# Vision transformer block: patch embedding, rotary attention and quantised feed-forward network

A Trainium2 kernel in raw Bass, and a series of changes to it. Each change is traced through the code, then its result is given.

The kernel runs three software pipelines in turn: a patch and query/key phase over 19 token tiles, an attention phase over 32 image pairs, and a feed-forward phase over the 19 tiles again. In each, `steps` unrolls the first and last steps and runs the middle as a `Fori` of two steps per trip, so that buffers with index `u` alternate. The tensor engine multiplies and transposes into fixed PSUM banks, the vector and scalar engines evacuate and normalise, GpSimd computes inverse roots and adds offsets, and the sync engine loads and stores. Nothing but semaphores orders the engines: as a rule a producer increments once per tile, a consumer of tile t waits for t + 1, and `war` makes a producer wait until a buffer's earlier tile has been consumed.

## The inputs

The reference program's inputs, by name, type and shape:

~~~text
x: float32 [64, 3, 96, 96]
L0_tok_cls_token: float32 [1, 1, 256]
L0_tok_cls_pos_embedding: float32 [1, 1, 256]
L0_tok_ln1_g: float32 [768]
L0_tok_ln1_b: float32 [768]
L0_tok_W: float32 [768, 256]
L0_tok_bias: float32 [256]
L0_tok_ln2_g: float32 [256]
L0_tok_ln2_b: float32 [256]
L0_attn_Wqkv: float32 [256, 768]
L0_attn_bqkv: float32 [768]
L0_attn_Wout: float32 [256, 256]
L0_attn_bout: float32 [256]
L0_ffn_W1: float32 [1024, 256]
L0_ffn_b1: float32 [1024]
L0_ffn_W2: float32 [256, 1024]
L0_ffn_b2: float32 [256]
~~~

## The kernel

This version passes the check below. Parts that the changes do not touch are left out, as marked.

~~~python
from contextlib import ExitStack
import numpy as np
import concourse.bass as bass
from concourse import mybir
ALU = mybir.AluOpType
ACT = mybir.ActivationFunctionType
AX = mybir.AxisListType
F32 = mybir.dt.float32
BF16 = mybir.dt.bfloat16
B, CH, IMG, PS = 64, 3, 96, 16
HP = IMG // PS
TOK = HP * HP + 1
D = 256
NH, HD = 16, 16
F = 1024
PD = CH * PS * PS
KP = PD // 128
NT = B * TOK // 128
RL = B * TOK - 128 * NT
COLS = B * TOK
NP = B // 2
PW = 2 * TOK
K3 = 3 * TOK
SPAN = 64 + TOK
V3 = 3 * TOK
VW = HD + 1
HG = 6
EPS = 1e-5
MAGIC = 12582912.0
QB = 127.0
NW = F * D
def head_order():
    return [4 * r + 2 * c + e for c in range(2) for r in range(4) for e in range(2)]
def shape_constants():
# ... lines 35 to 48 left out
    for r in range(K3):
        if r % TOK:
            y, x = divmod(r % TOK - 1, HP)
            ax, ay = np.float32(x) * om, np.float32(y) * om
            pe[r] = np.concatenate([np.sin(ax), np.cos(ax), np.sin(ay), np.cos(ay)])
    return np.concatenate([np.eye(128), cos.reshape(128, -1), sin.reshape(128, -1), vmask, pmask, part, patch, ~patch,
                           hot, pe], 1).astype(np.float32)
NTAB = 128 + 2 * (NT + 1) * HD + NH + 2 + 3 + 2 + TOK + D
def live(t, n):
    return not isinstance(t, int) or 0 <= t < n
def steps(eng, body, first, last, end):
    for s in range(first):
        body(s, s % 2)
    with eng.Fori(first, last - 1, 2) as s:
        body(s, 0)
        body(s + 1, 1)
    for s in range(last, end):
        body(s, s % 2)
def vit_block(nc, a, out):
    with ExitStack() as ctx:
        def sb(name, shape, dt=F32):
            return ctx.enter_context(nc.sbuf_tensor(name, shape, dt))
        def sem(name):
            return ctx.enter_context(nc.semaphore(name))
        tab = sb("tab", [128, NTAB])
        o = 128
        ident = tab[:, 0:128]
        cos_o, sin_o = o, o + (NT + 1) * HD
        o += 2 * (NT + 1) * HD
        vmask_o, pmask_o, part_o = o, o + NH, o + NH + 2
        patch_o, cls_o, hot_o, pe_o = part_o + 3, part_o + 4, part_o + 5, part_o + 5 + TOK
        w_in = sb("w_in", [128, KP, D])
# ... lines 81 to 92 left out
        PE_ROWS, C_ROWS, QK_ROWS, O_ROWS = (0, D), (D, 2 * D), (2 * D, 4 * D), (4 * D, 5 * D)
# ... lines 94 to 105 left out
        def carve(region, layout):
            at, made = 0, []
            for shape, dt in layout:
                n = int(np.prod(shape)) // (2 if dt == BF16 else 1)
                part = region[:, at:at + n]
                at += n
                if dt == BF16:
                    part = part.bitcast(BF16)
                if len(shape) > 1:
                    names = "abc"[:len(shape)]
                    sizes = {k: int(z) for k, z in zip(names, shape)}
                    part = part.rearrange(f"p ({' '.join(names)}) -> p {' '.join(names)}", **sizes)
                made.append(part)
            assert at <= region.shape[1], (at, region.shape)
            return made
        wide = 5 * D
        early = qkT[0:K3, :, :].rearrange("p m c -> p (m c)")
# ... lines 123 to 126 left out
        GPX = 6 * PD
# ... lines 128 to 131 left out
        later = carve(pix[:, GPX:NT * PD], 2 * [
            ([2, PW], F32), ([2, 2, PW], F32), ([NH], F32), ([NH * TOK], F32), ([HG, 128], F32), ([2, 2, V3], F32),
            ([2, NH * VW], F32), ([NH], F32), ([D], F32),
            ([2, 128], F32), ([D], BF16), ([2, 128], BF16), ([8], F32), ([D], F32)])
        qst, kst, mx, pr, pT, vds, vbd, rec, at, aS, nq, nT, sc, ob = zip(later[:14], later[14:])
        ps = ctx.enter_context(nc.psum_tensor("ps", [128, 8, 512], F32))
        names = (
            "apart ld_tab ld_w ld_g1 ld_g2 ld_qk ld_v ld_o ld_f1 ld_f2 ld_fb ld_cls ld_b "
            "cset crow bmix bsplit b_done wg_done hot_done "
            "x_stat x_aggr x_var x_rstd x_norm x_turned x_evac y_ready pos_ready y_stat y_aggr y_var y_rstd y_mid h_ready "
            "h_stat h_aggr h_var h_rstd h_norm h_turned h_stage h_canvas qk_ready qk_rot qk_sum qk_turned qk_canvas "
            "w_abs w_tot w_sc w_rc w_q w_done "
            "a_init a_stage s_ready s_max s_sub s_exp p_turned bank5 p5_evac p_evac v_evac v_turned v_block "
            "o_ready o_rec o_norm o_canvas "
            "g_stage z_ready r_sum r_stat r_aggr r_var r_rstd r_norm r_amax r_xs r_rc r_dsc r_rnd r_q r_bias n_turned "
            "n_evac f_ready f_scaled f_bias f_gelu f_amax f_xs f_rc f_dsc f_rnd f_q f_turned f_evac e_ready e_out "
            "stored0 stored1"
        ).split()
        S = {n: sem(n) for n in names}
        ld_x = [sem(f"ld_x{t}") for t in range(NT + 1)]
        def cols(canvas, t, n):
            return canvas[:, :, bass.ds(128 * t, n)]
        def spread_row(v, n, parts=128):
            return bass.AP(v.tensor, v.offset, [[0, parts], [1, n]])
        def two(name, shape, dt=F32):
            return [sb(f"{name}{u}", shape, dt) for u in range(2)]
        xn = two("xn", [128, PD])
        xT = two("xT", [128, KP, 128])
# ... lines 160 to 168 left out
        def rows(t):
            return RL if isinstance(t, int) and t == NT else 128
        def war(eng, s, t, behind=2):
            if not isinstance(t, int) or t >= behind:
                eng.wait_ge(S[s], t - behind + 1)
        def apart(eng, s, n):
            eng.wait_ge(s, n)
            eng.sem_inc(S["apart"], 1)
        ps_xT = bass.AP(ps, 0, [[4096, 128], [128, KP], [1, 128]])
        def ps_y(u):
            return ps[:, (2, 7)[u], 0:D]
        ps_pos = ps[:, 3, 0:D]
        ps_hT = ps[:, 4, 0:D].rearrange("p (k c) -> p k c", k=2)
        ps_qk = ps[:, 5, :]
        ps_qkT = ps[:, 6, :].rearrange("p (k c) -> p k c", k=4)
        ps_s = bass.AP(ps, 0, [[4096, 128], [512, 4], [TOK, 4], [1, TOK]])
        ps_pT = ps[:, 4, 0:5 * SPAN].rearrange("p (g c) -> p g c", c=SPAN)
        ps_p5 = ps[:, 5, 0:SPAN]
        ps_aT = ps[:, 5, 128:128 + 2 * SPAN].rearrange("p (m c) -> p m c", m=2)
        ps_v = ps[:, 5, 352:352 + 2 * PW].rearrange("p (m c) -> p m c", m=2)
        ps_vT = ps[:, 6, :]
        ps_w = ps[:, 6, 0:2]
        ps_o = ps[:, 7, 0:NH * VW].rearrange("p (h c) -> p h c", c=VW)
        ps_z = ps[:, 0, 0:D]
        ps_nT = ps[:, 1, 0:128].bitcast(BF16).rearrange("p (k c) -> p k c", k=2)
        def ps_f(u):
            return bass.AP(ps, 1024 + 1024 * u, [[4096, 128], [1, F]])
        ps_n2T = ps[:, 6, :].bitcast(BF16).rearrange("p (k c) -> p k c", k=8)
        ps_e = ps[:, 7, 0:D]
        FIRST, LAST = 6, NT
        A_FIRST, A_LAST = 4, NP
        F_FIRST = 8
        block = ctx.enter_context(nc.Block())
        @block.sync
        def _(sp):
            sp.dma_start(tab[:], a["table"]).then_inc(S["ld_tab"], 16)
            def load_x(t):
                n = rows(t)
                sp.dma_start(ximg[0:n, t, :], a["x"][128 * t:128 * t + n, :]).then_inc(ld_x[t], 16)
            load_x(0)
            sp.dma_start(w_in[:], a["W"].rearrange("(k p) n -> p k n", p=128)).then_inc(S["ld_w"], 16)
            load_x(1)
            load_x(2)
            sp.dma_start(w_qk[:], a["Wqk"].rearrange("(k p) n -> p k n", p=128)).then_inc(S["ld_qk"], 16)
            for t in range(3, NT + 1):
                load_x(t)
            sp.dma_start(w_v[:], a["Wv"].rearrange("(k p) n -> p k n", p=128)).then_inc(S["ld_v"], 16)
            sp.dma_start(b_v[:], a["bv"]).then_inc(S["ld_v"], 16)
            sp.dma_start(w_o[:], a["Wo"].rearrange("(k p) n -> p k n", p=128)).then_inc(S["ld_o"], 16)
            sp.wait_ge(S["x_norm"], 6)
            sp.dma_start(w1[:], a["W1"].rearrange("(k p) n -> p k n", p=128)).then_inc(S["ld_f1"], 16)
            sp.dma_start(w2[:], a["W2"].rearrange("(k p) n -> p k n", p=128)).then_inc(S["ld_f2"], 16)
            flat_out = out.rearrange("b t d -> (b t) d")
            for t in range(NT + 1):
                sp.wait_ge(S["e_out"], t + 1)
                n = rows(t)
                sp.dma_start(flat_out[128 * t:128 * t + n, :], ob[t % 2][0:n, :]).then_inc(S[f"stored{t % 2}"], 16)
            sp.wait_ge(S["stored0"], 16 * (NT // 2 + 1))
            sp.wait_ge(S["stored1"], 16 * (NT // 2))
        @block.tensor
        def _(pe):
            pe.wait_ge(S["ld_w"], 16)
            pe.wait_ge(S["ld_g1"], 32)
            for k in range(KP):
                mm = pe.matmul(ps[0:K3, 6, 0:D], bass.AP(b1n, k, [[KP, 128], [0, K3]]), w_in[:, k, :],
                               start=(k == 0), stop=(k == KP - 1))
            mm.then_inc(S["crow"], 1)
            pe.wait_ge(S["ld_tab"], 16)
# ... lines 237 to 239 left out
            def add_rows(dst, t, which, only=False):
                a0, a1 = which
                return pe.matmul(dst, hot[:, bass.ds(128 * t, rows(t))], pos_rows[:, a0:a1], start=only, stop=True)
            def turn_pixels(t, u):
                pe.wait_ge(S["x_norm"], t + 1)
                war(pe, "x_evac", t, 1)
                n = rows(t)
                for k in range(KP):
                    mm = pe.transpose(ps_xT[:, k, 0:n], xn[u][0:n, 128 * k:128 * k + 128], ident[0:n, 0:n])
                mm.then_inc(S["x_turned"], 1)
            def patch_product(t, u):
                pe.wait_ge(S["x_evac"], t + 1)
                war(pe, "y_mid", t)
                n = rows(t)
                for k in range(KP):
                    pe.matmul(ps_y(u)[0:n, :], xT[u][:, k, 0:n], w_in[:, k, :], start=(k == 0), stop=False)
                add_rows(ps_y(u)[0:n, :], t, C_ROWS).then_inc(S["y_ready"], 1)
            def position_rows(t):
                war(pe, "h_ready", t, 1)
                add_rows(ps_pos[0:rows(t), :], t, PE_ROWS, only=True).then_inc(S["pos_ready"], 1)
            def turn_h(t, u):
                pe.wait_ge(S["h_norm"], t + 1)
                war(pe, "h_canvas", t, 1)
                n = rows(t)
                for k in range(2):
                    mm = pe.transpose(ps_hT[:, k, 0:n], hn[u][0:n, 128 * k:128 * k + 128], ident[0:n, 0:n])
                mm.then_inc(S["h_turned"], 1)
            def qk_product(t, u):
                pe.wait_ge(S["h_stage"], t + 1)
                war(pe, "qk_rot", t, 1)
                n = rows(t)
                for k in range(2):
                    pe.matmul(ps_qk[0:n, :], hS[u][:, k, 0:n], w_qk[:, k, :], start=(k == 0), stop=False)
                add_rows(ps_qk[0:n, :], t, QK_ROWS).then_inc(S["qk_ready"], 1)
            def turn_qk(t, u):
                pe.wait_ge(S["qk_sum"], t + 1)
                war(pe, "qk_canvas", t, 1)
                n = rows(t)
                for k in range(4):
                    mm = pe.transpose(ps_qkT[:, k, 0:n], qr[u][0:n, 128 * k:128 * k + 128], ident[0:n, 0:n])
                mm.then_inc(S["qk_turned"], 1)
            pe.wait_ge(S["ld_qk"], 16)
            def patch_step(s, u):
# ... lines 283 to 292 left out
                if live(s - 2, NT + 1):
                    turn_h(s - 2, u)
            steps(pe, patch_step, FIRST, LAST, NT + 6)
            pe.wait_ge(S["w_abs"], 2)
            pe.matmul(ps_w, onesf[:, :], wabs[:, :], start=True, stop=True).then_inc(S["w_tot"], 1)
            pe.wait_ge(S["a_init"], 2)
            pe.wait_ge(S["ld_v"], 32)
            def scores(p, u):
                pe.wait_ge(S["a_stage"], p + 1)
                war(pe, "s_sub", p, 1)
                for c in range(2):
                    for r in range(4):
                        for i in range(2):
                            lhs = qst[u][32 * r:32 * r + 32, c, TOK * i:TOK * i + TOK]
                            rhs = kst[u][32 * r:32 * r + 32, :, c, TOK * i:TOK * i + TOK]
                            o0 = 2 * TOK * c
                            dst = ps[64 * i:64 * i + TOK, r, o0:o0 + 2 * TOK].rearrange("p (e t) -> p e t", e=2)
                            mm = pe.matmul(dst, lhs, rhs, start=True, stop=True)
                mm.then_inc(S["s_ready"], 1)
            def values(p, u):
                for m in range(2):
                    for k in range(2):
                        mm = pe.matmul(ps_v[:, m, :], w_v[:, k, 128 * m:128 * m + 128],
                                       hnT[:, k, bass.ds(PW * p, PW)], start=(k == 0), stop=(k == 1))
                return mm
            def turn_probs(p, u):
                pe.wait_ge(S["s_exp"], p + 1)
                war(pe, "p_evac", p, 1)
                for g in range(HG - 1):
                    mm = pe.transpose(ps_pT[0:V3, g, :], pr[u][0:SPAN, V3 * g:V3 * g + V3], ident[0:SPAN, 0:SPAN])
                mm.then_inc(S["p_turned"], 1)
            def turn_last_probs(p, u):
                return pe.transpose(ps_p5[0:TOK, :], pr[u][0:SPAN, V3 * (HG - 1):NH * TOK], ident[0:SPAN, 0:SPAN])
            def turn_values(p, u):
                pe.wait_ge(S["v_evac"], p + 1)
                war(pe, "v_block", p, 1)
                for i in range(2):
                    for m in range(2):
                        mm = pe.transpose(ps_vT[0:V3, D * i + 128 * m:D * i + 128 * m + 128], vds[u][:, m, i, :],
                                          ident)
                mm.then_inc(S["v_turned"], 1)
            def attend(p, u):
                pe.wait_ge(S["p_evac"], p + 1)
                pe.wait_ge(S["v_block"], p + 1)
                pe.wait_ge(S["p5_evac"], p + 1)
                war(pe, "o_norm", p, 1)
                for g in range(HG):
                    n = 3 * VW if g < HG - 1 else VW
                    k = V3 if g < HG - 1 else TOK
                    for i in range(2):
                        mm = pe.matmul(ps[64 * i:64 * i + TOK, 7, 3 * VW * g:3 * VW * g + n],
                                       pT[u][0:k, g, 64 * i:64 * i + TOK],
                                       vbd[u][0:k, i, 3 * VW * g:3 * VW * g + n], start=True, stop=True)
                mm.then_inc(S["o_ready"], 1)
            def turn_out(p, u):
                pe.wait_ge(S["o_norm"], p + 1)
                for m in range(2):
                    mm = pe.transpose(ps_aT[:, m, 0:SPAN], at[u][0:SPAN, 128 * m:128 * m + 128],
                                      ident[0:SPAN, 0:SPAN])
                return mm
            def attention_step(s, u):
                if live(s, NP):
                    scores(s, u)
                if live(s - 1, NP):
                    pe.wait_ge(S["v_evac"], s)
                    pe.wait_ge(S["s_exp"], s)
                if live(s - 2, NP):
                    pe.wait_ge(S["p5_evac"], s - 1)
                if live(s - 4, NP):
                    pe.wait_ge(S["o_canvas"], s - 3)
                if live(s, NP):
                    mm = values(s, u)
                if live(s - 1, NP):
                    mm = turn_last_probs(s - 1, 1 - u)
                if live(s - 3, NP):
                    mm = turn_out(s - 3, 1 - u)
                mm.then_inc(S["bank5"], 1)
                if live(s - 1, NP):
                    turn_probs(s - 1, 1 - u)
                    turn_values(s - 1, 1 - u)
                if live(s - 2, NP):
                    attend(s - 2, u)
            steps(pe, attention_step, A_FIRST, A_LAST, NP + 3)
            pe.wait_ge(S["ld_o"], 16)
            pe.wait_ge(S["w_done"], 2)
            def out_product(t, u):
                pe.wait_ge(S["g_stage"], t + 1)
                war(pe, "r_sum", t, 1)
                n = rows(t)
                for k in range(2):
                    pe.matmul(ps_z[0:n, :], aS[u][:, k, 0:n], w_o[:, k, :], start=(k == 0), stop=False)
                add_rows(ps_z[0:n, :], t, O_ROWS).then_inc(S["z_ready"], 1)
            def turn_n(t, u):
                pe.wait_ge(S["r_q"], t + 1)
                war(pe, "n_evac", t, 1)
                n = rows(t)
                for k in range(2):
                    mm = pe.transpose(ps_nT[:, k, 0:n], nq[u][0:n, 128 * k:128 * k + 128], identb[0:n, 0:n])
                mm.then_inc(S["n_turned"], 1)
            def up(t, u):
                pe.wait_ge(S["n_evac"], t + 1)
                war(pe, "f_scaled", t)
                n = rows(t)
                for j in range(2):
                    for k in range(2):
                        mm = pe.matmul(ps_f(u)[0:n, 512 * j:512 * j + 512], nT[u][:, k, 0:n],
                                       w1t[:, k, 512 * j:512 * j + 512], start=(k == 0), stop=(k == 1))
                mm.then_inc(S["f_ready"], 1)
            def turn_hidden(t, u):
                pe.wait_ge(S["f_q"], t + 1)
                war(pe, "f_evac", t, 1)
                n = rows(t)
                for k in range(8):
                    mm = pe.transpose(ps_n2T[:, k, 0:n], fq[u][0:n, 128 * k:128 * k + 128], identb[0:n, 0:n])
                mm.then_inc(S["f_turned"], 1)
            def down(t, u):
                pe.wait_ge(S["f_evac"], t + 1)
                war(pe, "e_out", t, 1)
                n = rows(t)
                for k in range(8):
                    mm = pe.matmul(ps_e[0:n, :], n2T[u][:, k, 0:n], w2t[:, k, :], start=(k == 0), stop=(k == 7))
                mm.then_inc(S["e_ready"], 1)
            def ffn_step(s, u):
                if live(s - 1, NT + 1):
                    out_product(s - 1, 1 - u)
                if live(s - 2, NT + 1):
                    turn_n(s - 2, u)
                if live(s - 3, NT + 1):
                    up(s - 3, 1 - u)
                if live(s - 5, NT + 1):
                    turn_hidden(s - 5, 1 - u)
                if live(s - 6, NT + 1):
                    down(s - 6, u)
            steps(pe, ffn_step, F_FIRST, LAST, NT + 7)
        @block.vector
        def _(v):
# ... lines 429 to 431 left out
            def tcol(o):
                return tab[0:K3, o:o + 1]
            v.wait_ge(S["ld_tab"], 16)
            v.wait_ge(S["ld_b"], 96)
# ... lines 436 to 462 left out
            v.tensor_tensor(w_in[:, :, :], w_in[:, :, :], g1[:, :].unsqueeze(2).to_broadcast([128, KP, D]), ALU.mult
                            ).then_inc(S["wg_done"], 1)
            v.tensor_copy(identb[:, :], ident).then_inc(S["cset"], 1)
            def pixels(t, n):
                return pix[0:n, bass.ds(PD * t, PD)]
# ... lines 468 to 478 left out
            def pixel_norm(t, u):
                v.wait_ge(S["x_rstd"], t + 1)
                war(v, "x_turned", t)
                n = rows(t)
                v.tensor_scalar(xn[u][0:n, :], pixels(t, n), mv[u][0:n, 0, 0:1], rs[u][0:n, 0:1], ALU.subtract,
                                ALU.mult).then_inc(S["x_norm"], 1)
            def y_stats(t, u):
                apart(v, S["y_ready"], t + 1)
                n = rows(t)
                v.bn_stats(st[u][0:n, 2, :], ps_y(u)[0:n, :]).then_inc(S["y_stat"], 1)
                apart(v, S["y_stat"], t + 1)
                v.bn_aggr(mv[u][0:n, 1, :], st[u][0:n, 2, :]).then_inc(S["y_aggr"], 1)
                v.wait_ge(S["y_aggr"], t + 1)
                v.tensor_scalar(rs[u][0:n, 1:2], mv[u][0:n, 1, 1:2], EPS, None, ALU.add).then_inc(S["y_var"], 1)
                v.scalar_tensor_tensor(out=ymid[u][0:n, :], in0=ps_y(u)[0:n, :], scalar=mv[u][0:n, 1, 0:1],
                                       in1=g2[0:n, :], op0=ALU.subtract, op1=ALU.mult).then_inc(S["y_mid"], 1)
# ... lines 495 to 508 left out
            def htile(t):
                return hflat[:, bass.ds(D * t, D)]
            def h_normalise(t, u):
                v.wait_ge(S["h_rstd"], t + 1)
                war(v, "h_turned", t)
                n = rows(t)
                v.tensor_scalar(hn[u][0:n, :], htile(t)[0:n], mv[u][0:n, 2, 0:1], rs[u][0:n, 2:3],
                                ALU.subtract, ALU.mult).then_inc(S["h_norm"], 1)
            def rotate(t, u):
                v.wait_ge(S["qk_ready"], t + 1)
                war(v, "qk_sum", t)
                n = rows(t)
                nh = 2 * NH
                tabc = tab[:, bass.ds(cos_o + HD * t, HD)]
                tabs = tab[:, bass.ds(sin_o + HD * t, HD)]
# ... lines 524 to 531 left out
            def patch_step(s, u):
                if isinstance(s, int) and s == FIRST - 1:
                    for t in range(FIRST, LAST):
                        v.wait_ge(ld_x[t], 16)
                if live(s - 2, NT + 1):
# ... lines 537 to 545 left out
                if live(s - 2, NT + 1):
                    h_normalise(s - 2, u)
            steps(v, patch_step, FIRST, LAST, NT + 5)
            v.wait_ge(S["qk_canvas"], NT + 1)
            v.wait_ge(S["h_canvas"], NT + 1)
            v.memset(ps[:, 0:4, :], 1.0)
            v.memset(ps[:, 7, :], 1.0)
            for u in range(2):
                v.tensor_copy(vbd[u][:, :, :].rearrange("p i (h c) -> p i h c", c=VW)[:, :, :, HD],
                              tab[:, vmask_o:vmask_o + NH].unsqueeze(1).to_broadcast([128, 2, NH])
                              ).then_inc(S["a_init"], 1)
            v.wait_ge(S["w_tot"], 1)
            v.tensor_scalar(wsc[:, :], ps_w, 1.0 / NW, EPS, ALU.mult, ALU.max).then_inc(S["w_sc"], 1)
# ... lines 559 to 568 left out
            def soften(p, u):
                v.wait_ge(S["s_ready"], p + 1)
                v.tensor_reduce(mx[u][:, :].rearrange("p (r h) -> p r h", r=4), ps_s, AX.X, ALU.max
                                ).then_inc(S["s_max"], 1)
                v.wait_ge(S["s_max"], p + 1)
                war(v, "p_turned", p)
                v.tensor_tensor(pr[u][:, :].rearrange("p (r h t) -> p r h t", r=4, h=4), ps_s,
                                mx[u][:, :].rearrange("p (r h) -> p r h", r=4).unsqueeze(3)
                                .to_broadcast([128, 4, 4, TOK]), ALU.subtract).then_inc(S["s_sub"], 1)
            def place_values(p, u):
                v.wait_ge(S["v_turned"], p + 1)
                war(v, "o_ready", p)
                m = tab[0:V3, vmask_o:vmask_o + NH]
                v.tensor_tensor(vbd[u][0:V3, :, :].rearrange("p i (h c) -> p i h c", c=VW)[:, :, :, 0:HD],
                                ps_vT[0:V3, :].rearrange("p (i h c) -> p i h c", i=2, c=HD),
                                bass.AP(m.tensor, m.offset, [[NTAB, V3], [0, 2], [1, NH], [0, HD]]), ALU.mult
                                ).then_inc(S["v_block"], 1)
            def normalise(p, u):
                v.wait_ge(S["o_ready"], p + 1)
                v.reciprocal(rec[u][:, :].unsqueeze(2), ps_o[:, :, HD:VW]).then_inc(S["o_rec"], 1)
                v.wait_ge(S["o_rec"], p + 1)
                if not isinstance(p, int) or p >= 2:
                    v.wait_ge(S["bank5"], p + 2)
                v.tensor_tensor(at[u][:, :].rearrange("p (h c) -> p h c", c=HD), ps_o[:, :, 0:HD],
                                rec[u][:, :].unsqueeze(2).to_broadcast([128, NH, HD]), ALU.mult
                                ).then_inc(S["o_norm"], 1)
            def attention_step(s, u):
                if live(s, NP):
                    soften(s, u)
                if live(s - 1, NP):
                    place_values(s - 1, 1 - u)
                if live(s - 2, NP):
                    normalise(s - 2, u)
            steps(v, attention_step, A_FIRST, A_LAST, NP + 2)
            v.wait_ge(S["ld_fb"], 32)
            def residual(t, u):
                v.wait_ge(S["z_ready"], t + 1)
                n = rows(t)
                v.tensor_tensor(htile(t)[0:n], ps_z[0:n, :], htile(t)[0:n], ALU.add).then_inc(S["r_sum"], 1)
                apart(v, S["r_sum"], t + 1)
                v.bn_stats(st[u][0:n, 0, :], htile(t)[0:n]).then_inc(S["r_stat"], 1)
                apart(v, S["r_stat"], t + 1)
                v.bn_aggr(mv[u][0:n, 3, :], st[u][0:n, 0, :]).then_inc(S["r_aggr"], 1)
                v.wait_ge(S["r_aggr"], t + 1)
                v.tensor_scalar(rs[u][0:n, 3:4], mv[u][0:n, 3, 1:2], EPS, None, ALU.add).then_inc(S["r_var"], 1)
            def quantise(t, u):
                v.wait_ge(S["r_rstd"], t + 1)
                n = rows(t)
                v.tensor_scalar(hn[u][0:n, :], htile(t)[0:n], mv[u][0:n, 3, 0:1], rs[u][0:n, 3:4],
                                ALU.subtract, ALU.mult).then_inc(S["r_norm"], 1)
                v.wait_ge(S["r_norm"], t + 1)
                war(v, "f_scaled", t)
                scales(hn[u][0:n, :], u, n, 0, t, "r")
                v.tensor_scalar(hn[u][0:n, :], hn[u][0:n, :], sc[u][0:n, 2:3], MAGIC, ALU.mult, ALU.add
                                ).then_inc(S["r_rnd"], 1)
                v.wait_ge(S["r_rnd"], t + 1)
                war(v, "n_turned", t)
                v.tensor_scalar(nq[u][0:n, :], hn[u][0:n, :], -MAGIC, None, ALU.add).then_inc(S["r_q"], 1)
            def scales(src, u, n, i, t, x):
                c = 4 * i
                v.tensor_reduce(sc[u][0:n, c:c + 1], src, AX.X, ALU.max, apply_absolute_value=True).then_inc(S[f"{x}_amax"], 1)
                v.wait_ge(S[f"{x}_amax"], t + 1)
                v.tensor_scalar(sc[u][0:n, c + 1:c + 2], sc[u][0:n, c:c + 1], EPS, 1.0 / QB, ALU.max, ALU.mult
                                ).then_inc(S[f"{x}_xs"], 1)
                v.wait_ge(S[f"{x}_xs"], t + 1)
                v.reciprocal(sc[u][0:n, c + 2:c + 3], sc[u][0:n, c + 1:c + 2]).then_inc(S[f"{x}_rc"], 1)
                v.tensor_scalar(sc[u][0:n, c + 3:c + 4], sc[u][0:n, c + 1:c + 2], wsc[0:n, i:i + 1], None, ALU.mult
                                ).then_inc(S[f"{x}_dsc"], 1)
                v.wait_ge(S[f"{x}_rc"], t + 1)
            def quantise_hidden(t, u):
                v.wait_ge(S["f_gelu"], t + 1)
                n = rows(t)
                scales(hd[u][0:n, :], u, n, 1, t, "f")
                v.tensor_scalar(hd[u][0:n, :], hd[u][0:n, :], sc[u][0:n, 6:7], MAGIC, ALU.mult, ALU.add
                                ).then_inc(S["f_rnd"], 1)
                v.wait_ge(S["f_rnd"], t + 1)
                war(v, "f_turned", t)
                v.tensor_scalar(fq[u][0:n, :], hd[u][0:n, :], -MAGIC, None, ALU.add).then_inc(S["f_q"], 1)
            def finish(t, u):
                v.wait_ge(S["e_ready"], t + 1)
                v.wait_ge(S["r_bias"], t + 1)
                v.wait_ge(S["f_dsc"], t + 1)
                if not isinstance(t, int) or t >= 2:
                    v.wait_ge(S[f"stored{u}"], 8 * (t - u))
                n = rows(t)
                v.scalar_tensor_tensor(out=ob[u][0:n, :], in0=ps_e[0:n, :], scalar=sc[u][0:n, 7:8],
                                       in1=htile(t)[0:n], op0=ALU.mult, op1=ALU.add).then_inc(S["e_out"], 1)
            def ffn_step(s, u):
                if live(s - 1, NT + 1):
                    residual(s - 1, 1 - u)
                if live(s - 6, NT + 1):
                    finish(s - 6, u)
                if live(s - 4, NT + 1):
                    quantise_hidden(s - 4, u)
                if live(s - 1, NT + 1):
                    quantise(s - 1, 1 - u)
            steps(v, ffn_step, F_FIRST, LAST, NT + 7)
        @block.scalar
        def _(act):
# ... lines 668 to 682 left out
            def pixels_out(t, u):
                act.wait_ge(S["x_turned"], t + 1)
                war(act, "y_ready", t)
                n = rows(t)
                act.activation(xT[u][:, :, 0:n], ps_xT[:, :, 0:n], ACT.Copy).then_inc(S["x_evac"], 1)
            def h_out(t, u):
                act.wait_ge(S["h_turned"], t + 1)
                war(act, "qk_ready", t)
                n = rows(t)
                src = ps_hT
                act.activation(hS[u][:, :, 0:n], src[:, :, 0:n], ACT.Copy).then_inc(S["h_stage"], 1)
                to_canvas(hnT, src, t, "h_canvas")
            def to_canvas(canvas, src, t, done):
                n = rows(t)
                act.activation(cols(canvas, t, n), src[:, :, 0:n], ACT.Copy).then_inc(S[done], 1)
            def qk_out(t, u):
                act.wait_ge(S["qk_turned"], t + 1)
                to_canvas(qkT, ps_qkT, t, "qk_canvas")
            def patch_step(s, u):
                if live(s - 5, NT + 1):
                    qk_out(s - 5, 1 - u)
                if live(s, NT + 1):
                    pixels_out(s, u)
                if live(s - 2, NT + 1):
                    h_out(s - 2, u)
            steps(act, patch_step, FIRST, LAST, NT + 6)
            act.wait_ge(S["ld_f1"], 16)
            act.activation(w1t[:, :, :], w1[:, :, :], ACT.Abs, accum_out=wabs[:, 0:1]).then_inc(S["w_abs"], 1)
            act.wait_ge(S["ld_f2"], 16)
            act.activation(w2t[:, :, :], w2[:, :, :], ACT.Abs, accum_out=wabs[:, 1:2]).then_inc(S["w_abs"], 1)
            act.wait_ge(S["ld_v"], 32)
            def values_out(p, u):
                war(act, "v_turned", p)
                for m in range(2):
                    src = ps_v[:, m, :]
                    src = bass.AP(src.tensor, src.offset, [[4096, 128], [TOK, 2], [0, 3], [1, TOK]])
                    ins = act.activation(vds[u][:, m, :, :].rearrange("p i (r t) -> p i r t", r=3), src, ACT.Identity,
                                         bias=b_v[:, m:m + 1])
                ins.then_inc(S["v_evac"], 1)
            def last_probs_out(p, u):
                war(act, "o_ready", p)
                act.activation(pT[u][0:TOK, HG - 1, 0:SPAN], ps_p5[0:TOK, :], ACT.Copy).then_inc(S["p5_evac"], 1)
            def probs_out(p, u):
                act.wait_ge(S["p_turned"], p + 1)
                act.activation(pT[u][0:V3, 0:HG - 1, 0:SPAN], ps_pT[0:V3], ACT.Copy).then_inc(S["p_evac"], 1)
            def exponentials(p, u):
                act.wait_ge(S["s_sub"], p + 1)
                act.activation(pr[u][:, :], pr[u][:, :], ACT.Exp, scale=HD ** -0.5).then_inc(S["s_exp"], 1)
            def attended_out(p, u):
                dst = qkT[:, 0:2, bass.ds(PW * p, PW)].rearrange("p m (i t) -> p m i t", i=2)
                src = bass.AP(ps, 5 * 512 + 128, [[4096, 128], [SPAN, 2], [64, 2], [1, TOK]])
                act.activation(dst, src, ACT.Copy).then_inc(S["o_canvas"], 1)
            def attention_step(s, u):
                act.wait_ge(S["bank5"], s + 1)
                if live(s, NP):
                    values_out(s, u)
                if live(s - 1, NP):
                    last_probs_out(s - 1, 1 - u)
                if live(s - 3, NP):
                    attended_out(s - 3, 1 - u)
                if live(s - 1, NP):
                    probs_out(s - 1, 1 - u)
                if live(s, NP):
                    exponentials(s, u)
            steps(act, attention_step, A_FIRST, A_LAST, NP + 3)
            act.preload_act_table(ACT.Gelu)
            def n_out(t, u):
                act.wait_ge(S["n_turned"], t + 1)
                war(act, "f_ready", t)
                n = rows(t)
                act.activation(nT[u][:, :, 0:n], ps_nT[:, :, 0:n], ACT.Copy).then_inc(S["n_evac"], 1)
            def hidden_scaled(t, u):
                act.wait_ge(S["f_ready"], t + 1)
                act.wait_ge(S["r_dsc"], t + 1)
                war(act, "f_q", t)
                n = rows(t)
                act.activation(hd[u][0:n, :], ps_f(u)[0:n, :], ACT.Copy, scale=sc[u][0:n, 3:4]
                               ).then_inc(S["f_scaled"], 1)
            def gelu(t, u):
                act.wait_ge(S["f_bias"], t + 1)
                n = rows(t)
                act.activation(hd[u][0:n, :], hd[u][0:n, :], ACT.Gelu).then_inc(S["f_gelu"], 1)
            def hidden_out(t, u):
                act.wait_ge(S["f_turned"], t + 1)
                war(act, "e_ready", t)
                n = rows(t)
                act.activation(n2T[u][:, :, 0:n], ps_n2T[:, :, 0:n], ACT.Copy).then_inc(S["f_evac"], 1)
            def ffn_step(s, u):
                if live(s - 2, NT + 1):
                    n_out(s - 2, u)
                if live(s - 4, NT + 1):
                    gelu(s - 4, u)
                if live(s - 3, NT + 1):
                    hidden_scaled(s - 3, 1 - u)
                if live(s - 5, NT + 1):
                    hidden_out(s - 5, 1 - u)
            steps(act, ffn_step, F_FIRST, LAST, NT + 6)
        @block.gpsimd
        def _(pool):
            pool.wait_ge(S["cset"], 1)
            def inverse_root(i, t, u, ready, done):
                pool.wait_ge(S[ready], t + 1)
                n = rows(t)
                pool.tensor_tensor(rs[u][0:n, i:i + 1], rs[u][0:n, i:i + 1], nhalf[0:n, :], ALU.pow
                                   ).then_inc(S[done], 1)
            def add_rotated(t, u):
                pool.wait_ge(S["qk_rot"], t + 1)
                war(pool, "qk_turned", t)
                n = rows(t)
                pool.tensor_tensor(qr[u][0:n, :], qa[u][0:n, :], qb[u][0:n, :], ALU.add).then_inc(S["qk_sum"], 1)
            def patch_step(s, u):
                if live(s - 2, NT + 1):
                    inverse_root(1, s - 2, u, "y_var", "y_rstd")
                if live(s, NT + 1):
                    inverse_root(0, s, u, "x_var", "x_rstd")
                if live(s - 2, NT + 1):
                    inverse_root(2, s - 2, u, "h_var", "h_rstd")
                if live(s - 4, NT + 1):
                    add_rotated(s - 4, u)
            steps(pool, patch_step, FIRST, LAST, NT + 5)
            pool.wait_ge(S["qk_canvas"], NT + 1)
            def stage_pair(p, u):
                war(pool, "s_ready", p)
                pool.tensor_tensor(qst[u][:, :, :], qkT[:, 0:2, bass.ds(PW * p, PW)],
                                   bass.AP(ones_c, 0, [[1, 128], [0, 2], [0, PW]]), ALU.mult)
                kc = qkT[:, 2:4, bass.ds(PW * p, PW)]
                m = tab[:, pmask_o:pmask_o + 2]
                for e in range(2):
                    ins = pool.tensor_tensor(kst[u][:, e, :, :], kc,
                                             bass.AP(m.tensor, m.offset + e, [[NTAB, 128], [0, 2], [0, PW]]), ALU.mult)
                ins.then_inc(S["a_stage"], 1)
            def stage_step(s, u):
                if live(s, NP):
                    stage_pair(s, u)
            steps(pool, stage_step, A_FIRST, A_LAST, NP)
            pool.wait_ge(S["o_canvas"], NP)
            pool.wait_ge(S["ld_fb"], 32)
            def gather(t, u):
                war(pool, "z_ready", t)
                n = rows(t)
                pool.tensor_tensor(aS[u][:, :, 0:n], qkT[:, 0:2, bass.ds(128 * t, n)],
                                   bass.AP(ones_c, 0, [[1, 128], [0, 2], [0, n]]), ALU.mult
                                   ).then_inc(S["g_stage"], 1)
            def add_down_offset(t, u):
                pool.wait_ge(S["r_norm"], t + 1)
                n = rows(t)
                ht = h[:, :, :].rearrange("p t d -> p (t d)")[:, bass.ds(D * t, D)][0:n]
                pool.tensor_tensor(ht, ht, fb2[0:n, :], ALU.add).then_inc(S["r_bias"], 1)
            def add_up_offset(t, u):
                pool.wait_ge(S["f_scaled"], t + 1)
                n = rows(t)
                pool.tensor_tensor(hd[u][0:n, :], hd[u][0:n, :], fb1[0:n, :], ALU.add).then_inc(S["f_bias"], 1)
            def ffn_step(s, u):
                if live(s - 1, NT + 1):
                    inverse_root(3, s - 1, 1 - u, "r_var", "r_rstd")
                if live(s, NT + 1):
                    gather(s, u)
                if live(s - 3, NT + 1):
                    add_up_offset(s - 3, 1 - u)
                if live(s - 1, NT + 1):
                    add_down_offset(s - 1, 1 - u)
            steps(pool, ffn_step, F_FIRST, LAST, NT + 4)
_IN = (("x", (B * TOK, PD)), ("table", (128, NTAB)), ("W", (PD, D)),
       ("ln1_g", (128, KP)), ("ln1_b", (128, KP)), ("bias", (D,)), ("ln2_g", (D,)), ("ln2_b", (D,)),
       ("cls_token", (D,)), ("cls_pos", (D,)), ("Wqk", (D, 2 * D)), ("Wv", (D, D)), ("bqk", (2 * D,)), ("bv", (128, 2)),
       ("Wo", (D, D)), ("bout", (D,)), ("W1", (D, F)), ("b1", (F,)), ("W2", (F, D)), ("b2", (D,)))
def kernel(x, L0_tok_cls_token, L0_tok_cls_pos_embedding, L0_tok_ln1_g, L0_tok_ln1_b, L0_tok_W, L0_tok_bias,
           L0_tok_ln2_g, L0_tok_ln2_b, L0_attn_Wqkv, L0_attn_bqkv, L0_attn_Wout, L0_attn_bout, L0_ffn_W1,
           L0_ffn_b1, L0_ffn_W2, L0_ffn_b2):
    import concourse.bacc as _bacc
    from concourse import mybir as _mybir
    from concourse.bass_utils import run_bass_kernel_spmd as _run
    def by_partition(v):
        return np.asarray(v).reshape(-1, 128).T
    def qk_columns(v):
        v = np.asarray(v)
        lead = v.shape[:-1]
        heads = v.reshape(lead + (3, NH, HD))[..., 0:2, :, :]
        return heads[..., head_order(), :].reshape(lead + (2 * D,))
    x = np.asarray(x)
    patches = np.zeros((B, TOK, PD), x.dtype)
# ... lines 864 to 876 left out
    for name, shape in _IN:
        feed[f"in_{name}"] = np.ascontiguousarray(arrays[name])
        args[name] = nc.dram_tensor(f"in_{name}", shape, _mybir.dt.float32, kind="ExternalInput").ap()
    out = nc.dram_tensor("out", (B, TOK, D), _mybir.dt.float32, kind="ExternalOutput").ap()
    vit_block(nc, args, out)
    r = _run(nc, [feed], core_ids=[0])
    return r.results[0]["out"]
~~~

## The check

Each version is built for the chip and then run in the instruction-level simulator with its race detector on. The run must end, and the outputs must be finite and agree with the reference within bounds. A version can fail by a data race (a PSUM bank conflict among them), a semaphore race, a deadlock, NaN or inf, wrong values, a read of memory that it has not written, or a refusal by the build. The simulator fills memory that was never written with NaN and refuses most reads of bytes that still belong to an earlier tile.

## Change 1, to the kernel above

~~~diff
--- before.py
+++ after.py
@@ -195,8 +195,8 @@
             return bass.AP(ps, 1024 + 1024 * u, [[4096, 128], [1, F]])
         ps_n2T = ps[:, 6, :].bitcast(BF16).rearrange("p (k c) -> p k c", k=8)
         ps_e = ps[:, 7, 0:D]
-        FIRST, LAST = 6, NT
-        A_FIRST, A_LAST = 4, NP
+        FIRST, LAST = 8, NT
+        A_FIRST, A_LAST = 6, NP
         F_FIRST = 8
         block = ctx.enter_context(nc.Block())
         @block.sync
~~~

The change raises `FIRST` from 6 to 8 and `A_FIRST` from 4 to 6, so more patch and attention steps are unrolled before each `Fori`. Two things are to be checked: whether the unrolled steps and the two-step loop bodies still cover every step once with the right buffer parity, and whether the `ld_x` waits taken at `FIRST - 1` cover every tile the loop reads.

`steps` unrolls `range(first)`, runs `Fori(first, last - 1, 2)` with two bodies per trip, and ends with `range(last, end)`. With `FIRST` 8 and `LAST` 18 the counter takes 8, 10, 12, 14 and 16, so the bodies run steps 8 to 17. With `A_FIRST` 6 and `A_LAST` 32 it takes 6 to 30 and the bodies run 6 to 31. Both starts are even, so the literal 0 and 1 equal `s % 2`. Inside a loop `live` is always true and `war` always waits. That fits: the lowest indices are 8 - 5 = 3 and 6 - 4 = 2, the highest 17 and 31.

At step 7 the vector engine waits on `ld_x[8]` to `ld_x[17]`, one semaphore per tile, the same set as the loop's steps. GpSimd's `inverse_root(0, s, u, "x_var", "x_rstd")` and the scalar engine's `pixels_out(s, u)` take pixel tile s in step s, and tile 18 lies outside the loop. The sync engine issues all 19 `load_x` before its first wait, `sp.wait_ge(S["x_norm"], 6)`, so these waits close no circle.

Verdict: it passes the check.

Result: the version passed the check.

## Change 2, to the kernel above

~~~diff
--- before.py
+++ after.py
@@ -141,11 +141,11 @@
             "x_stat x_aggr x_var x_rstd x_norm x_turned x_evac y_ready pos_ready y_stat y_aggr y_var y_rstd y_mid h_ready "
             "h_stat h_aggr h_var h_rstd h_norm h_turned h_stage h_canvas qk_ready qk_rot qk_sum qk_turned qk_canvas "
             "w_abs w_tot w_sc w_rc w_q w_done "
-            "a_init a_stage s_ready s_max s_sub s_exp p_turned bank5 p5_evac p_evac v_evac v_turned v_block "
-            "o_ready o_rec o_norm o_canvas "
+            "a_init a_stage s_ready s_max s_sub s_exp p_turned p5_turned p5_evac p_evac v_ready v_evac v_turned v_block "
+            "o_ready o_rec o_norm o_turned o_canvas "
             "g_stage z_ready r_sum r_stat r_aggr r_var r_rstd r_norm r_amax r_xs r_rc r_dsc r_rnd r_q r_bias n_turned "
             "n_evac f_ready f_scaled f_bias f_gelu f_amax f_xs f_rc f_dsc f_rnd f_q f_turned f_evac e_ready e_out "
-            "stored0 stored1"
+            "stored"
         ).split()
         S = {n: sem(n) for n in names}
         ld_x = [sem(f"ld_x{t}") for t in range(NT + 1)]
@@ -222,9 +222,8 @@
             for t in range(NT + 1):
                 sp.wait_ge(S["e_out"], t + 1)
                 n = rows(t)
-                sp.dma_start(flat_out[128 * t:128 * t + n, :], ob[t % 2][0:n, :]).then_inc(S[f"stored{t % 2}"], 16)
-            sp.wait_ge(S["stored0"], 16 * (NT // 2 + 1))
-            sp.wait_ge(S["stored1"], 16 * (NT // 2))
+                sp.dma_start(flat_out[128 * t:128 * t + n, :], ob[t % 2][0:n, :]).then_inc(S["stored"], 16)
+            sp.wait_ge(S["stored"], 16 * (NT + 1))
         @block.tensor
         def _(pe):
             pe.wait_ge(S["ld_w"], 16)
@@ -314,7 +313,7 @@
                     for k in range(2):
                         mm = pe.matmul(ps_v[:, m, :], w_v[:, k, 128 * m:128 * m + 128],
                                        hnT[:, k, bass.ds(PW * p, PW)], start=(k == 0), stop=(k == 1))
-                return mm
+                mm.then_inc(S["v_ready"], 1)
             def turn_probs(p, u):
                 pe.wait_ge(S["s_exp"], p + 1)
                 war(pe, "p_evac", p, 1)
@@ -322,7 +321,8 @@
                     mm = pe.transpose(ps_pT[0:V3, g, :], pr[u][0:SPAN, V3 * g:V3 * g + V3], ident[0:SPAN, 0:SPAN])
                 mm.then_inc(S["p_turned"], 1)
             def turn_last_probs(p, u):
-                return pe.transpose(ps_p5[0:TOK, :], pr[u][0:SPAN, V3 * (HG - 1):NH * TOK], ident[0:SPAN, 0:SPAN])
+                pe.transpose(ps_p5[0:TOK, :], pr[u][0:SPAN, V3 * (HG - 1):NH * TOK], ident[0:SPAN, 0:SPAN]
+                             ).then_inc(S["p5_turned"], 1)
             def turn_values(p, u):
                 pe.wait_ge(S["v_evac"], p + 1)
                 war(pe, "v_block", p, 1)
@@ -349,7 +349,7 @@
                 for m in range(2):
                     mm = pe.transpose(ps_aT[:, m, 0:SPAN], at[u][0:SPAN, 128 * m:128 * m + 128],
                                       ident[0:SPAN, 0:SPAN])
-                return mm
+                mm.then_inc(S["o_turned"], 1)
             def attention_step(s, u):
                 if live(s, NP):
                     scores(s, u)
@@ -361,12 +361,11 @@
                 if live(s - 4, NP):
                     pe.wait_ge(S["o_canvas"], s - 3)
                 if live(s, NP):
-                    mm = values(s, u)
+                    values(s, u)
                 if live(s - 1, NP):
-                    mm = turn_last_probs(s - 1, 1 - u)
+                    turn_last_probs(s - 1, 1 - u)
                 if live(s - 3, NP):
-                    mm = turn_out(s - 3, 1 - u)
-                mm.then_inc(S["bank5"], 1)
+                    turn_out(s - 3, 1 - u)
                 if live(s - 1, NP):
                     turn_probs(s - 1, 1 - u)
                     turn_values(s - 1, 1 - u)
@@ -587,8 +586,7 @@
                 v.wait_ge(S["o_ready"], p + 1)
                 v.reciprocal(rec[u][:, :].unsqueeze(2), ps_o[:, :, HD:VW]).then_inc(S["o_rec"], 1)
                 v.wait_ge(S["o_rec"], p + 1)
-                if not isinstance(p, int) or p >= 2:
-                    v.wait_ge(S["bank5"], p + 2)
+                war(v, "o_turned", p)
                 v.tensor_tensor(at[u][:, :].rearrange("p (h c) -> p h c", c=HD), ps_o[:, :, 0:HD],
                                 rec[u][:, :].unsqueeze(2).to_broadcast([128, NH, HD]), ALU.mult
                                 ).then_inc(S["o_norm"], 1)
@@ -617,7 +615,6 @@
                 v.tensor_scalar(hn[u][0:n, :], htile(t)[0:n], mv[u][0:n, 3, 0:1], rs[u][0:n, 3:4],
                                 ALU.subtract, ALU.mult).then_inc(S["r_norm"], 1)
                 v.wait_ge(S["r_norm"], t + 1)
-                war(v, "f_scaled", t)
                 scales(hn[u][0:n, :], u, n, 0, t, "r")
                 v.tensor_scalar(hn[u][0:n, :], hn[u][0:n, :], sc[u][0:n, 2:3], MAGIC, ALU.mult, ALU.add
                                 ).then_inc(S["r_rnd"], 1)
@@ -649,7 +646,7 @@
                 v.wait_ge(S["r_bias"], t + 1)
                 v.wait_ge(S["f_dsc"], t + 1)
                 if not isinstance(t, int) or t >= 2:
-                    v.wait_ge(S[f"stored{u}"], 8 * (t - u))
+                    v.wait_ge(S["stored"], 16 * (t - 1))
                 n = rows(t)
                 v.scalar_tensor_tensor(out=ob[u][0:n, :], in0=ps_e[0:n, :], scalar=sc[u][0:n, 7:8],
                                        in1=htile(t)[0:n], op0=ALU.mult, op1=ALU.add).then_inc(S["e_out"], 1)
@@ -712,6 +709,7 @@
             act.activation(w2t[:, :, :], w2[:, :, :], ACT.Abs, accum_out=wabs[:, 1:2]).then_inc(S["w_abs"], 1)
             act.wait_ge(S["ld_v"], 32)
             def values_out(p, u):
+                act.wait_ge(S["v_ready"], p + 1)
                 war(act, "v_turned", p)
                 for m in range(2):
                     src = ps_v[:, m, :]
@@ -720,6 +718,7 @@
                                          bias=b_v[:, m:m + 1])
                 ins.then_inc(S["v_evac"], 1)
             def last_probs_out(p, u):
+                act.wait_ge(S["p5_turned"], p + 1)
                 war(act, "o_ready", p)
                 act.activation(pT[u][0:TOK, HG - 1, 0:SPAN], ps_p5[0:TOK, :], ACT.Copy).then_inc(S["p5_evac"], 1)
             def probs_out(p, u):
@@ -729,11 +728,11 @@
                 act.wait_ge(S["s_sub"], p + 1)
                 act.activation(pr[u][:, :], pr[u][:, :], ACT.Exp, scale=HD ** -0.5).then_inc(S["s_exp"], 1)
             def attended_out(p, u):
+                act.wait_ge(S["o_turned"], p + 1)
                 dst = qkT[:, 0:2, bass.ds(PW * p, PW)].rearrange("p m (i t) -> p m i t", i=2)
                 src = bass.AP(ps, 5 * 512 + 128, [[4096, 128], [SPAN, 2], [64, 2], [1, TOK]])
                 act.activation(dst, src, ACT.Copy).then_inc(S["o_canvas"], 1)
             def attention_step(s, u):
-                act.wait_ge(S["bank5"], s + 1)
                 if live(s, NP):
                     values_out(s, u)
                 if live(s - 1, NP):
~~~

The change splits `bank5` into `v_ready`, `p5_turned` and `o_turned`, merges `stored0` and `stored1` into `stored`, and drops the `f_scaled` wait from `quantise`. Two things are to be checked: whether `quantise` and `finish` overwrite `sc[u]` and `ob[u]` only after `hidden_scaled` and the store two tiles back are done with them, and whether the scalar engine never reads bank 5 while matmuls or transposes write it.

`quantise(s - 1, 1 - u)` writes columns 0 to 3 of `sc`, and `hidden_scaled(s - 3, 1 - u)` reads column 3 of the same buffer. The vector engine has then waited for `f_gelu` only up to tile s - 4, and `r_rstd` follows `add_up_offset` of tile s - 4, so tile s - 3 is uncovered. `finish` waits on `stored`, to which the store of tile t - 1 also adds, so `ob[u]` is unproven. Both faults lie in `ffn_step`, after all attention steps.

In attention step 1 the tensor engine runs `values(1, 1)`, which raises `v_ready` to 2, then `turn_last_probs(0, 0)` with no wait between. The latter writes `ps_p5[0:TOK, :]`: bank 5, partitions 0 to 36. The scalar engine's `values_out(1, 1)` waits only for `v_ready` of 2, since `war` skips p = 1, and reads `ps_v`, bank 5, on 128 partitions. `p5_turned` is awaited later, in `last_probs_out`. The columns differ, but the Trainium skill's PSUM page counts any two engines in one bank and quadrant at once as a collision that corrupts reads.

Verdict: it fails with a data race.

Result: the version failed with a data race.

~~~text
PsumBankConflict: PSUM bank conflict (core 0): Activation READ(ps) and the earlier PE WRITE(ps) both use PSUM bank 5, partitions 0-31, and nothing orders them: the earlier instruction is PE instruction #485 and engine Activation is only synchronized with PE instructions through #484. Two engines may not access one 2048-byte PSUM bank within the same 32-partition quadrant at the same time, reads included and whether or not their bytes overlap (here partitions 0-36 on PE and 0-127 on Activation): the bank is one single-ported RAM per partition and the hardware does not arbitrate. On trn2 the NEFF runs to completion and NRT reports TRAINIUM_NC_ERROR_TYPE_PSUM_COLLISION (NRT_EXEC_COMPLETED_WITH_ERR, code 1004), a colliding read can return corrupted data and a colliding Activation or DVE write is mostly dropped; measured for every pairing of a PE write, an Activation read or write and a DVE read or write in one block, clean across quadrants and across banks. Order the two with a semaphore wait, or put them on different banks. (neuron-cc's scheduler fences such pairs, in a pass concourse does not run; Tile serializes the accesses to each PSUM bank.)
[cut]
~~~

## Change 3, to the kernel above

~~~diff
--- before.py
+++ after.py
@@ -833,14 +833,14 @@
                 n = rows(t)
                 pool.tensor_tensor(hd[u][0:n, :], hd[u][0:n, :], fb1[0:n, :], ALU.add).then_inc(S["f_bias"], 1)
             def ffn_step(s, u):
-                if live(s - 1, NT + 1):
-                    inverse_root(3, s - 1, 1 - u, "r_var", "r_rstd")
                 if live(s, NT + 1):
                     gather(s, u)
                 if live(s - 3, NT + 1):
                     add_up_offset(s - 3, 1 - u)
+                if live(s - 2, NT + 1):
+                    add_down_offset(s - 2, u)
                 if live(s - 1, NT + 1):
-                    add_down_offset(s - 1, 1 - u)
+                    inverse_root(3, s - 1, 1 - u, "r_var", "r_rstd")
             steps(pool, ffn_step, F_FIRST, LAST, NT + 4)
 _IN = (("x", (B * TOK, PD)), ("table", (128, NTAB)), ("W", (PD, D)),
        ("ln1_g", (128, KP)), ("ln1_b", (128, KP)), ("bias", (D,)), ("ln2_g", (D,)), ("ln2_b", (D,)),
~~~

The change moves `inverse_root` to the end of the GpSimd `ffn_step` and runs `add_down_offset` one step later, on tile s - 2, ahead of it. Two things are to be checked: whether `add_up_offset` can get its `f_scaled` count without needing the `r_rstd` now issued after it, and whether `add_down_offset` still updates every tile of `h` after `r_norm` and before `finish` reads it.

`add_up_offset(s - 3, 1 - u)` waits for `f_scaled` of s - 2, which `hidden_scaled(s - 3)` gives in scalar step s. Ahead of it there, `n_out(s - 2)` needs `turn_n(s - 2)`, hence `r_q` from `quantise(s - 2)`, hence `r_rstd` of s - 1. GpSimd issued that in step s - 1. `gelu(s - 4)` needs `f_bias` from GpSimd step s - 1, `up(s - 3)` needs `n_out(s - 3)`, and the `f_q` wait needs `quantise_hidden(s - 5)` of vector step s - 1. None of these needs `r_rstd` of s, the count now issued last, so no circle closes.

`add_down_offset(s - 2, u)` runs for s = 2 to 20, and the steps run from 0 to 21, so all 19 tiles of `h` are updated once. It waits for `r_norm` of s - 1, raised by `quantise(s - 2)` after its read of `htile`; that too rests on the `r_rstd` of step s - 1. `finish(t)` waits for `r_bias` of t + 1 in vector step t + 6, while GpSimd raises it in step t + 2. The read therefore follows the update.

Verdict: it passes the check.

Result: the version passed the check.
